# FFN up-projection moved to a three-term float32r split, with both layers' weights prepared at start-up and stored over attention scratch and unused stream slots

A Trainium2 kernel in raw Bass, reviewed for correctness before it was run.

## The reference

~~~python
import numpy as np
import os as _os
import jax
import jax.numpy as jnp
def _softmax(x, axis=-1):
    return jax.nn.softmax(x, axis=axis)
def _gelu(x):
    return jax.nn.gelu(x, approximate=True)
def _silu(x):
    return jax.nn.silu(x)
def _sigmoid(x):
    return jax.nn.sigmoid(x)
def _layernorm(x, axis=-1, eps=1e-05):
    m = jnp.mean(x, axis=axis, keepdims=True)
    v = jnp.var(x, axis=axis, keepdims=True)
    return (x - m) / jnp.sqrt(v + eps)
def _scatter_add(tgt, idx, src, axis=0):
    return tgt.at[idx].add(src)
def _segment_sum(src, seg, n):
    return jax.ops.segment_sum(src, seg, n)
kernel_name = 'mk_seq_postln_d1_jaxref_r8_7fd003'
def setup_inputs(seed: int=0):
    np.random.seed(seed)
    _w = jnp.asarray
    def _L0_attn_setup():
        import jax, jax.numpy as jnp
        import numpy as np
        D_MODEL = 128
        NUM_HEADS = 16
        HEAD_DIM = D_MODEL // NUM_HEADS
        DILATION = 2
        SEGMENT = 128
        OFFSET = 0
        key = jax.random.key(seed)
        x = jax.random.normal(key, (4, 1024, D_MODEL), dtype=jnp.float32)
        return {'x': x}
    _L0_attn_in = _L0_attn_setup()
    def _L0_ffn_setup():
        import jax, jax.numpy as jnp
        import numpy as np
        DIM = 128
        DEPTH = 2
        HEADS = 8
        DIM_HEAD = 64
        WINDOW = 64
        INNER = HEADS * DIM_HEAD
        HID = int(DIM * 4 * 2 / 3)
        B, N = (2, 1024)
        QK_SCALE = 8.0
        def shift_token(t):
            t1, t2 = jnp.split(t, 2, axis=-1)
            t2 = jnp.pad(t2, ((0, 0), (1, 0), (0, 0)))[:, :-1]
            return jnp.concatenate([t1, t2], axis=-1)
        def l2norm(t):
            return t / jnp.clip(jnp.linalg.norm(t, axis=-1, keepdims=True), 1e-12)
        def rotate_half(x):
            x1, x2 = jnp.split(x, 2, axis=-1)
            return jnp.concatenate([-x2, x1], axis=-1)
        def rotary_xpos(q, k):
            n = q.shape[-2]
            half_idx = jnp.arange(0, DIM_HEAD, 2, dtype=jnp.float32)
            inv_freq = 1.0 / 10000.0 ** (half_idx / DIM_HEAD)
            t = jnp.arange(n, dtype=jnp.float32)
            freqs = t[:, None] * inv_freq[None, :]
            freqs = jnp.concatenate([freqs, freqs], axis=-1)
            base = (half_idx + 0.4 * DIM_HEAD) / (1.4 * DIM_HEAD)
            power = (t - n // 2) / float(WINDOW // 2)
            scale = base[None, :] ** power[:, None]
            scale = jnp.concatenate([scale, scale], axis=-1)
            cos, sin = (jnp.cos(freqs), jnp.sin(freqs))
            q = q * cos * scale + rotate_half(q) * sin * scale
            k = k * cos / scale + rotate_half(k) * sin / scale
            return (q, k)
        def local_attention(q, k, v):
            b, h, n, d = q.shape
            w = n // WINDOW
            bq = q.reshape(b, h, w, WINDOW, d) * QK_SCALE
            bk = k.reshape(b, h, w, WINDOW, d)
            bv = v.reshape(b, h, w, WINDOW, d)
            def look_around(t):
                p = jnp.pad(t, ((0, 0), (0, 0), (1, 0), (0, 0), (0, 0)))
                return jnp.concatenate([p[:, :, :w], p[:, :, 1:]], axis=3)
            bk, bv = (look_around(bk), look_around(bv))
            bt = jnp.arange(n).reshape(w, WINDOW)
            btp = jnp.pad(bt, ((1, 0), (0, 0)), constant_values=-1)
            btk = jnp.concatenate([btp[:w], btp[1:]], axis=1)
            sim = jnp.einsum('bhwid,bhwjd->bhwij', bq, bk)
            i = bt[:, :, None]
            j = btk[:, None, :]
            mask = (i < j) | (i > j + WINDOW) | (j == -1)
            sim = jnp.where(mask, -jnp.finfo(sim.dtype).max, sim)
            attn = jax.nn.softmax(sim, axis=-1)
            out = jnp.einsum('bhwij,bhwjd->bhwid', attn, bv)
            return out.reshape(b, h, n, d)
        def _layer(x, wqkv, qs, ksc, wo, lg, lb, w1, b1, w2, b2):
            b, n, _ = x.shape
            h = shift_token(x)
            qkv = h @ wqkv
            q, k, v = jnp.split(qkv, 3, axis=-1)
            to_heads = lambda t: t.reshape(b, n, HEADS, DIM_HEAD).transpose(0, 2, 1, 3)
            q, k, v = (to_heads(q), to_heads(k), to_heads(v))
            q = l2norm(q) * qs
            k = l2norm(k) * ksc
            q, k = rotary_xpos(q, k)
            o = local_attention(q, k, v)
            o = o.transpose(0, 2, 1, 3).reshape(b, n, INNER)
            x = x + o @ wo
            h = shift_token(x)
            mu = h.mean(-1, keepdims=True)
            var = h.var(-1, keepdims=True)
            h = (h - mu) / jnp.sqrt(var + 1e-05) * lg + lb
            h = h @ w1 + b1
            a, g = jnp.split(h, 2, axis=-1)
            h = a * jax.nn.gelu(g, approximate=False)
            x = x + h @ w2 + b2
            return x
        key = jax.random.key(seed)
        ks = jax.random.split(key, 6)
        return {'x': jax.random.normal(ks[0], (B, N, DIM), jnp.float32), 'wqkv': jax.random.normal(ks[1], (DEPTH, DIM, 3 * INNER), jnp.float32) * 0.02, 'q_scale': jnp.ones((DEPTH, DIM_HEAD), jnp.float32), 'k_scale': jnp.ones((DEPTH, DIM_HEAD), jnp.float32), 'wo': jax.random.normal(ks[2], (DEPTH, INNER, DIM), jnp.float32) * 0.02, 'ln_g': jnp.ones((DEPTH, DIM), jnp.float32), 'ln_b': jnp.zeros((DEPTH, DIM), jnp.float32), 'w1': jax.random.normal(ks[3], (DEPTH, DIM, 2 * HID), jnp.float32) * 0.02, 'b1': jnp.zeros((DEPTH, 2 * HID), jnp.float32), 'w2': jax.random.normal(ks[4], (DEPTH, HID, DIM), jnp.float32) * 0.02, 'b2': jnp.zeros((DEPTH, DIM), jnp.float32)}
    _L0_ffn_in = _L0_ffn_setup()
    _d = {'L0_attn_x': _L0_attn_in['x'], 'L0_ffn_wqkv': _L0_ffn_in['wqkv'], 'L0_ffn_q_scale': _L0_ffn_in['q_scale'], 'L0_ffn_k_scale': _L0_ffn_in['k_scale'], 'L0_ffn_wo': _L0_ffn_in['wo'], 'L0_ffn_ln_g': _L0_ffn_in['ln_g'], 'L0_ffn_ln_b': _L0_ffn_in['ln_b'], 'L0_ffn_w1': _L0_ffn_in['w1'], 'L0_ffn_b1': _L0_ffn_in['b1'], 'L0_ffn_w2': _L0_ffn_in['w2'], 'L0_ffn_b2': _L0_ffn_in['b2']}
    _x0 = _d['L0_attn_x']
    _d['L0_attn_x'] = jax.random.normal(jax.random.fold_in(jax.random.key(seed), 1), (8, 256, 128), dtype=_x0.dtype)
    del _x0
    return _d
def reference(L0_attn_x, L0_ffn_wqkv, L0_ffn_q_scale, L0_ffn_k_scale, L0_ffn_wo, L0_ffn_ln_g, L0_ffn_ln_b, L0_ffn_w1, L0_ffn_b1, L0_ffn_w2, L0_ffn_b2):
    def _L0_attn_ref(x):
        import jax, jax.numpy as jnp
        import numpy as np
        D_MODEL = 128
        NUM_HEADS = 16
        HEAD_DIM = D_MODEL // NUM_HEADS
        DILATION = 2
        SEGMENT = 128
        OFFSET = 0
        b, n, d = x.shape
        n_seg = n // SEGMENT
        k = SEGMENT // DILATION
        local_idx = OFFSET + DILATION * jnp.arange(k)
        global_idx = SEGMENT * jnp.arange(n_seg)[:, None] + local_idx[None, :]
        xs = x[:, global_idx, :]
        qh = xs.reshape(b, n_seg, k, NUM_HEADS, HEAD_DIM)
        scale = 1.0 / jnp.sqrt(jnp.asarray(HEAD_DIM, dtype=xs.dtype))
        scores = jnp.einsum('bsqhd,bskhd->bshqk', qh, qh) * scale
        attn = jax.nn.softmax(scores, axis=-1)
        seg_out = jnp.einsum('bshqk,bskhd->bsqhd', attn, qh)
        a_os = seg_out.reshape(b, n_seg * k, d)
        idx = jnp.broadcast_to(global_idx.reshape(-1), (b, n_seg * k))
        a_denoms = a_os.sum(axis=-1)
        def mix(o_b, den_b, idx_b):
            sums = jnp.zeros((n,), o_b.dtype).at[idx_b].add(den_b)
            alphas = den_b / sums[idx_b]
            return jnp.zeros((n, d), o_b.dtype).at[idx_b].add(o_b * alphas[:, None])
        return jax.vmap(mix)(a_os, a_denoms, idx)
    def _L0_ffn_ref(x, wqkv, q_scale, k_scale, wo, ln_g, ln_b, w1, b1, w2, b2):
        import jax, jax.numpy as jnp
        import numpy as np
        DIM = 128
        DEPTH = 2
        HEADS = 8
        DIM_HEAD = 64
        WINDOW = 64
        INNER = HEADS * DIM_HEAD
        HID = int(DIM * 4 * 2 / 3)
        B, N = (2, 1024)
        QK_SCALE = 8.0
        def shift_token(t):
            t1, t2 = jnp.split(t, 2, axis=-1)
            t2 = jnp.pad(t2, ((0, 0), (1, 0), (0, 0)))[:, :-1]
            return jnp.concatenate([t1, t2], axis=-1)
        def l2norm(t):
            return t / jnp.clip(jnp.linalg.norm(t, axis=-1, keepdims=True), 1e-12)
        def rotate_half(x):
            x1, x2 = jnp.split(x, 2, axis=-1)
            return jnp.concatenate([-x2, x1], axis=-1)
        def rotary_xpos(q, k):
            n = q.shape[-2]
            half_idx = jnp.arange(0, DIM_HEAD, 2, dtype=jnp.float32)
            inv_freq = 1.0 / 10000.0 ** (half_idx / DIM_HEAD)
            t = jnp.arange(n, dtype=jnp.float32)
            freqs = t[:, None] * inv_freq[None, :]
            freqs = jnp.concatenate([freqs, freqs], axis=-1)
            base = (half_idx + 0.4 * DIM_HEAD) / (1.4 * DIM_HEAD)
            power = (t - n // 2) / float(WINDOW // 2)
            scale = base[None, :] ** power[:, None]
            scale = jnp.concatenate([scale, scale], axis=-1)
            cos, sin = (jnp.cos(freqs), jnp.sin(freqs))
            q = q * cos * scale + rotate_half(q) * sin * scale
            k = k * cos / scale + rotate_half(k) * sin / scale
            return (q, k)
        def local_attention(q, k, v):
            b, h, n, d = q.shape
            w = n // WINDOW
            bq = q.reshape(b, h, w, WINDOW, d) * QK_SCALE
            bk = k.reshape(b, h, w, WINDOW, d)
            bv = v.reshape(b, h, w, WINDOW, d)
            def look_around(t):
                p = jnp.pad(t, ((0, 0), (0, 0), (1, 0), (0, 0), (0, 0)))
                return jnp.concatenate([p[:, :, :w], p[:, :, 1:]], axis=3)
            bk, bv = (look_around(bk), look_around(bv))
            bt = jnp.arange(n).reshape(w, WINDOW)
            btp = jnp.pad(bt, ((1, 0), (0, 0)), constant_values=-1)
            btk = jnp.concatenate([btp[:w], btp[1:]], axis=1)
            sim = jnp.einsum('bhwid,bhwjd->bhwij', bq, bk)
            i = bt[:, :, None]
            j = btk[:, None, :]
            mask = (i < j) | (i > j + WINDOW) | (j == -1)
            sim = jnp.where(mask, -jnp.finfo(sim.dtype).max, sim)
            attn = jax.nn.softmax(sim, axis=-1)
            out = jnp.einsum('bhwij,bhwjd->bhwid', attn, bv)
            return out.reshape(b, h, n, d)
        def _layer(x, wqkv, qs, ksc, wo, lg, lb, w1, b1, w2, b2):
            b, n, _ = x.shape
            h = shift_token(x)
            qkv = h @ wqkv
            q, k, v = jnp.split(qkv, 3, axis=-1)
            to_heads = lambda t: t.reshape(b, n, HEADS, DIM_HEAD).transpose(0, 2, 1, 3)
            q, k, v = (to_heads(q), to_heads(k), to_heads(v))
            q = l2norm(q) * qs
            k = l2norm(k) * ksc
            q, k = rotary_xpos(q, k)
            o = local_attention(q, k, v)
            o = o.transpose(0, 2, 1, 3).reshape(b, n, INNER)
            x = x + o @ wo
            h = shift_token(x)
            mu = h.mean(-1, keepdims=True)
            var = h.var(-1, keepdims=True)
            h = (h - mu) / jnp.sqrt(var + 1e-05) * lg + lb
            h = h @ w1 + b1
            a, g = jnp.split(h, 2, axis=-1)
            h = a * jax.nn.gelu(g, approximate=False)
            x = x + h @ w2 + b2
            return x
        for l in range(DEPTH):
            x = _layer(x, wqkv[l], q_scale[l], k_scale[l], wo[l], ln_g[l], ln_b[l], w1[l], b1[l], w2[l], b2[l])
        return x
    x = L0_attn_x
    x = _layernorm(x + _L0_attn_ref(x), axis=-1)
    x = _layernorm(x + _L0_ffn_ref(x, L0_ffn_wqkv, L0_ffn_q_scale, L0_ffn_k_scale, L0_ffn_wo, L0_ffn_ln_g, L0_ffn_ln_b, L0_ffn_w1, L0_ffn_b1, L0_ffn_w2, L0_ffn_b2), axis=-1)
    return x
_drawn_inputs = setup_inputs
def setup_inputs(seed=0):
    import zlib
    import numpy as np
    out = dict(_drawn_inputs(seed))
    spreads = {'L0_ffn_q_scale': (1.0, 0.6),
     'L0_ffn_k_scale': (1.0, 0.6),
     'L0_ffn_ln_g': (1.0, 0.6),
     'L0_ffn_ln_b': (0.0, 0.8),
     'L0_ffn_b1': (0.0, 0.8),
     'L0_ffn_b2': (0.0, 0.456)}
    factors = {'L0_ffn_wqkv': 3.314, 'L0_ffn_wo': 3.306, 'L0_ffn_w1': 6.216, 'L0_ffn_w2': 6.114}
    for name, (base, spread) in spreads.items():
        noise = np.random.default_rng([zlib.crc32(name.encode()), seed]).standard_normal(out[name].shape)
        drawn = base * np.exp(spread * noise) if base else spread * noise
        out[name] = jnp.asarray(drawn.astype(out[name].dtype))
    for name, factor in factors.items():
        out[name] = (out[name] * factor).astype(out[name].dtype)
    return out
~~~

## The kernel before

This version passed the check below.

Parts that the change does not touch are left out, as marked.

~~~python
from contextlib import ExitStack
import concourse.bass as bass
from concourse import mybir
ALU = mybir.AluOpType
ACT = mybir.ActivationFunctionType
AX = mybir.AxisListType
F32 = mybir.dt.float32
F32R = mybir.dt.float32r
BF16 = mybir.dt.bfloat16
P = 128
BATCH, SEQ, DIM = 8, 256, 128
TILES = SEQ // P
DEPTH, HEADS, DH, WINDOW = 2, 8, 64, 64
INNER = HEADS * DH
BLOCKS = INNER // P
HID = int(DIM * 4 * 2 / 3)
CHUNK = -(-HID // 3)
CHUNKS = [(c * CHUNK, min(CHUNK, HID - c * CHUNK)) for c in range(3)]
STEPS = DEPTH * BATCH
QK_SCALE = 8.0
A_HEADS, A_DH = 16, 8
A_KEYS = 64
A_PAIRS = A_HEADS // 2
EPS = 1e-5
MASKED = -1e30
NORM_FLOOR = 1e-24
# ... lines 27 to 51 left out
def build(nc, x, wqkv, q_scale, k_scale, wo, ln_g, ln_b, w1, b1, w2, b2,
          c_rotary, c_mask, c_ident, c_group, out):
    with ExitStack() as ctx:
        def sb(name, shape, dt=F32):
            return ctx.enter_context(nc.sbuf_tensor(name, shape, dt))
        def psum(name, shape):
            return ctx.enter_context(nc.psum_tensor(name, shape, F32))
        def sem(name):
            return ctx.enter_context(nc.semaphore(name))
# ... lines 61 to 67 left out
        SLOT = [4 * (h % 2) + h // 2 for h in range(HEADS)]
# ... lines 69 to 71 left out
        mask_bf = sb("mask_bf", [P, TILES, P], BF16)
        rot_const = sb("rot_const", [P, TILES, 4, DH])
        rot_tab = sb("rot_tab", [P, DEPTH, TILES, 4, DH])
        head_scale = sb("head_scale", [P, DEPTH, 2, DH])
        group = sb("group", [P, 4])
        minus_half = sb("minus_half", [P, 16])
        table_use = sb("table_use", [P, 1])
        wqkv_sb = sb("wqkv_sb", [P, DEPTH, 3, INNER])
        wqkv_hi = sb("wqkv_hi", [P, DEPTH, 3, INNER], F32R)
        wqkv_lo = sb("wqkv_lo", [P, DEPTH, 3, INNER], F32R)
        wo_sb = sb("wo_sb", [P, DEPTH, BLOCKS, DIM])
        w2_sb = sb("w2_sb", [CHUNK, DEPTH, 3, DIM])
        w1_sb = sb("w1_sb", [P, 2 * HID])
        ln_gb = sb("ln_gb", [P, 2])
        b1_sb = sb("b1_sb", [CHUNK, 2, 3])
        b2_sb = sb("b2_sb", [P, DIM])
        X = sb("X", [P, (DEPTH + 1) * BATCH, TILES, DIM])
        a_x = sb("a_x", [P, BATCH, 2, DIM])
        a_xv = sb("a_xv", [P, BATCH, 2, DIM])
        a_in = sb("a_in", [P, DIM])
        a_xT = sb("a_xT", [P, P])
        a_xTg = sb("a_xTg", [P, 2, 4, A_KEYS])
        a_max = sb("a_max", [P, A_HEADS])
        a_dif = sb("a_dif", [P, A_HEADS, A_KEYS])
        a_exp = sb("a_exp", [P, A_HEADS, A_KEYS])
        a_expT = sb("a_expT", [P, A_PAIRS, P])
        a_v = sb("a_v", [P, 2, A_PAIRS, 2, A_DH + 1])
        a_o9 = sb("a_o9", [P, BATCH, A_HEADS, A_DH + 1])
        a_rec = sb("a_rec", [P, BATCH, A_HEADS])
        a_o = sb("a_o", [P, BATCH, A_HEADS, A_DH])
        a_den = sb("a_den", [P, BATCH])
        a_rden = sb("a_rden", [P, BATCH])
        a_alpha = sb("a_alpha", [P, BATCH])
        a_y = sb("a_y", [P, BATCH, DIM])
        a_st = sb("a_st", [P, BATCH, 2, 6])
        a_mv = sb("a_mv", [P, BATCH, 2, 2])
        a_ve = sb("a_ve", [P, BATCH, 2])
        a_rstd = sb("a_rstd", [P, BATCH, 2])
# ... lines 110 to 136 left out
        o_sb = sb("o_sb", [P, INNER])
        oT = sb("oT", [P, BLOCKS, P])
        x1_parts = sb("x1_parts", [P, TILES, 3, DIM // 2])
        x1 = x1_parts[:, :, ::2, :]
        h2 = x1_parts[:, :, 0:2, :].rearrange("p t s d -> p t (s d)")
        x1b = mask32
        h2n = sb("h2n", [P, TILES, DIM])
        st = sb("st", [P, TILES, 6])
        mv = sb("mv", [P, TILES, 2])
        ve = sb("ve", [P, TILES])
        rstd = sb("rstd", [P, TILES])
        h2T = sb("h2T", [P, SEQ])
        split = wqkv_sb[:, 0, :, :].rearrange("p k (c n) -> p (k c) n", n=SEQ)
        gelu, gated = split[0:CHUNK, 0:3, :], split[0:CHUNK, 3:6, :]
        split = wqkv_sb[:, 1, :, :].rearrange("p k (c t d) -> p (k c) t d", t=TILES, d=DIM)
        f_y, f_out = split[:, 0, :, :], split[:, 1, :, :]
        f_st = sb("f_st", [P, TILES, 6])
        f_mv = sb("f_mv", [P, TILES, 2])
        f_ve = sb("f_ve", [P, TILES])
        f_rstd = sb("f_rstd", [P, TILES])
        s_ax_first = sem("s_ax_first")
        s_ax = sem("s_ax")
        s_whi, s_wlo = sem("s_whi"), sem("s_wlo")
        s_const = sem("s_const")
        s_tab = sem("s_tab")
        s_wqkv = sem("s_wqkv")
        s_wts = sem("s_wts")
        s_ffnw = sem("s_ffnw")
        s_zero = sem("s_zero")
        s_table = sem("s_table")
        s_setup = sem("s_setup")
        s_bf = sem("s_bf")
        s_rot = sem("s_rot")
        s_ain = sem("s_ain")
        s_axT_ps = sem("s_axT_ps")
        s_axT = sem("s_axT")
# ... lines 173 to 205 left out
        s_ss, s_ssf, s_rnorm = sem2("s_ss"), sem2("s_ssf"), sem2("s_rnorm")
        s_qrot, s_krot, s_knorm = sem2("s_qrot"), sem2("s_krot"), sem2("s_knorm")
        s_qT_ps, s_kT_ps, s_qT, s_kT = sem2("s_qT_ps"), sem2("s_kT_ps"), sem2("s_qT"), sem2("s_kT")
        s_s_ps = sem2("s_s_ps")
        s_sc8, s_smax, s_nbias = sem2("s_sc8"), sem2("s_smax"), sem2("s_nbias")
        s_pa, s_pb = sem2("s_pa"), sem2("s_pb")
        s_paT_ps, s_pbT_ps, s_paT, s_pbT = sem2("s_paT_ps"), sem2("s_pbT_ps"), sem2("s_paT"), sem2("s_pbT")
        s_o_ps, s_rsum, s_o = sem2("s_o_ps"), sem2("s_rsum"), sem2("s_o")
        s_oT_ps, s_oT, s_wo_ps, s_x1 = sem2("s_oT_ps"), sem2("s_oT"), sem2("s_wo_ps"), sem2("s_x1")
        s_h2 = sem("s_h2")
        s_x1b = sem("s_x1b")
        s_st, s_mv, s_ve, s_rstd, s_h2n = sem("s_st"), sem("s_mv"), sem("s_ve"), sem("s_rstd"), sem("s_h2n")
        s_h2T_ps, s_h2T = sem("s_h2T_ps"), sem("s_h2T")
        s_params = sem("s_params")
        s_w1_ps, s_gelu, s_gated = ([sem(f"{n}{c}") for c in range(3)] for n in ("s_w1_ps", "s_gelu", "s_gated"))
        s_w2_ps = sem("s_w2_ps")
        s_fy, s_fst, s_fmv, s_fve, s_frstd, s_fout, s_fdma = (
            sem(n) for n in ("s_fy", "s_fst", "s_fmv", "s_fve", "s_frstd", "s_fout", "s_fdma"))
        def exists(n):
            return not isinstance(n, int) or 0 <= n < STEPS
        def layer(n):
            return n // BATCH
        def heads(ap):
            return ap.rearrange("p (h d) -> p h d", h=HEADS)
        shifted = (((slice(0, 64), slice(0, SEQ)), bank_v[0:64, 0:SEQ]),
                   ((slice(64, P), slice(1, SEQ)), bank_v[64:P, 0:SEQ - 1]))
        FULL = 3
        LAST_NORM = DEPTH * BATCH - BATCH + 3
        def walk(eng, body, first=-1):
            for u in range(first, FULL):
                body(u, False)
            with eng.Fori(FULL, LAST_NORM) as u:
                body(u, False)
            with eng.Fori(LAST_NORM, STEPS - 1) as u:
                body(u, True)
            for u in range(STEPS - 1, STEPS + 3):
                body(u, True)
        def ffn_weights(eng, l):
            eng.dma_start(w1_sb[:, :], w1[l]).then_inc(s_ffnw, 16)
            eng.dma_start(ln_gb[:, 0:1], ln_g[l].rearrange("(p o) -> p o", o=1)).then_inc(s_ffnw, 16)
            eng.dma_start(ln_gb[:, 1:2], ln_b[l].rearrange("(p o) -> p o", o=1)).then_inc(s_ffnw, 16)
            for half in range(2):
                for c, (at, size) in enumerate(CHUNKS):
                    eng.dma_start(b1_sb[0:size, half, c:c + 1],
                                  b1[l, half * HID + at:half * HID + at + size].rearrange("(p o) -> p o", o=1)
                                  ).then_inc(s_ffnw, 16)
            eng.dma_start(b2_sb[:, :], b2[l].partition_broadcast(P)).then_inc(s_ffnw, 16)
        FFN_DMAS = 10
        CONST_DMAS = 2
        TAB_DMAS = 4
        WTS_DMAS = 4
        A_HALF = BATCH // 2
        block = ctx.enter_context(nc.Block())
        @block.sync
        def _(sp):
            xq = x.rearrange("b (q two) d -> q b two d", two=2)
            sp.dma_start(a_x[:, 0:1, :, :], xq[:, 0:1]).then_inc(s_ax_first, 16)
            sp.dma_start(ident[:, :], c_ident).then_inc(s_const, 16)
            sp.dma_start(group[:, :], c_group).then_inc(s_const, 16)
            sp.dma_start(a_x[:, 1:BATCH, :, :], xq[:, 1:BATCH]).then_inc(s_ax, 16)
# ... lines 266 to 271 left out
            sp.dma_start(head_scale[:, :, 0, :], q_scale.partition_broadcast(P)).then_inc(s_tab, 16)
            sp.dma_start(head_scale[:, :, 1, :], k_scale.partition_broadcast(P)).then_inc(s_tab, 16)
            for l in range(DEPTH):
                sp.dma_start(wqkv_sb[:, l, :, :], wqkv[l].rearrange("p (k n) -> p k n", k=3)).then_inc(s_wqkv, 16)
            sp.dma_start(wo_sb[:, :, :, :].rearrange("p l k n -> p (l k) n"),
                         wo.rearrange("l (k p) n -> p (l k) n", p=P)).then_inc(s_wts, 16)
            for l in range(DEPTH):
                sp.dma_start(w2_sb[:, l, 0:2, :],
                             w2[l, 0:2 * CHUNK, :].rearrange("(c p) n -> p c n", p=CHUNK)).then_inc(s_wts, 16)
            sp.dma_start(w2_sb[0:HID - 2 * CHUNK, :, 2, :],
                         w2[:, 2 * CHUNK:HID, :].rearrange("l p n -> p l n")).then_inc(s_wts, 16)
            ffn_weights(sp, 0)
            def place_stream(half):
                part = slice(half * A_HALF, half * A_HALF + A_HALF)
                sp.wait_ge(s_axn, half + 1)
                for s in range(2):
                    for odd in range(2):
                        sp.dma_start(X[odd:P:2, part, s, :], a_xn[64 * s:64 * s + 64, part, odd, :]
                                     ).then_inc(s_ax_dma, 16)
                sp.wait_ge(s_ax_dma, 64 * half + 64)
                sp.sem_inc(x_ready, A_HALF)
            def count(value):
                return value if isinstance(value, int) else sp.to_reg(value)
            def body(n, norm):
                u, p, o, b = count(n - 1), count(n - 2), count(n - 3), n - 1 - LAST_NORM
# ... lines 297 to 304 left out
                    if exists(n - 3):
                        sp.wait_ge(s_o_ps[1], p)
                    sp.wait_ge(s_v[1], u)
                    sp.wait_ge(s_V0, V0_before)
                    sp.dma_start(V1[:, :], V1_next[:, :]).then_inc(s_vmix, 16)
                    sp.dma_start(Vmix[0:64, :], V1_next[0:64, :]).then_inc(s_vmix, 16)
                    sp.dma_start(Vmix[64:P, :], V0[64:P, :]).then_inc(s_vmix, 16)
                if isinstance(o, int) and o == BATCH:
                    sp.wait_ge(s_x1b, BATCH)
                    for c in range(3):
                        sp.wait_ge(s_gated[c], BATCH)
                    ffn_weights(sp, 1)
                if exists(o):
                    if exists(n - 4):
                        sp.wait_ge(s_h2n, o)
                    sp.wait_ge(s_x1[0], p)
                    sp.dma_start(x1_parts[0:1, 1, 1, :], x1_parts[P - 1:P, 0, 2, :]).then_inc(s_h2, 16)
                    sp.wait_ge(s_x1[1], p)
                    sp.dma_start(x1_parts[1:P, :, 1, :], x1_parts[0:P - 1, :, 2, :]).then_inc(s_h2, 16)
                if isinstance(o, int) and o == BATCH:
                    sp.wait_ge(s_ffnw, 32 * FFN_DMAS)
                if exists(o):
                    sp.sem_inc(s_params, 1)
                if exists(u):
                    if exists(p):
                        sp.wait_ge(s_o_ps[0], u)
                        sp.wait_ge(s_vmix, mixed_before)
                    sp.wait_ge(s_v[0], n)
                    sp.dma_start(V0[:, :], V0_next[:, :]).then_inc(s_V0, 16)
                if norm:
                    sp.wait_ge(s_fout, b + 1)
                    sp.dma_start(out_v[:, bass.ds(b, 1), :, :].rearrange("p o t d -> p (o t) d"), f_out[:, :, :]
                                 ).then_inc(s_fdma, 16)
            out_v = out.rearrange("b (t p) d -> p b t d", p=P)
            place_stream(0)
            sp.wait_ge(s_ffnw, 16 * FFN_DMAS)
            for n in range(FULL + 1):
                body(n, False)
# ... lines 343 to 353 left out
        def _(pool):
            pool.wait_ge(s_tab, 16 * TAB_DMAS)
            for l in range(DEPTH):
                for t in range(TILES):
                    for kind in range(4):
                        scale = head_scale[:, l, kind // 2, :]
                        table, to = rot_const[:, t, kind, :], rot_tab[:, l, t, kind, :]
                        if kind % 2:
                            scale, table, to = (a.rearrange("p (s d) -> p s d", s=2) for a in (scale, table, to))
                            scale = scale[:, ::-1, :]
                        nc.gpsimd.tensor_tensor(to, table, scale, ALU.mult).then_inc(s_rot, 1)
            for l in range(DEPTH):
                pool.wait_ge(s_whi, l + 1)
                nc.gpsimd.tensor_tensor(wqkv_lo[:, l, :, :], wqkv_sb[:, l, :, :], wqkv_hi[:, l, :, :].bitcast(F32),
                                        ALU.subtract).then_inc(s_wlo, 1)
            pool.wait_ge(s_setup, 5)
            def a_power(half):
                part = slice(half * A_HALF, half * A_HALF + A_HALF)
                pool.wait_ge(s_ave, half + 1)
                nc.gpsimd.tensor_tensor(a_rstd[:, part, :].rearrange("p b i -> p (b i)"),
                                        a_ve[:, part, :].rearrange("p b i -> p (b i)"),
                                        minus_half[:, 0:2 * A_HALF], ALU.pow).then_inc(s_arstd, 1)
            def add_rotated(n, t, which):
                pool.wait_ge((s_q_rotd, s_k_rotd)[which][t], n + 1)
                if which == 0 and exists(n - 1):
                    pool.wait_ge(s_qT_ps[t], n)
                nc.gpsimd.tensor_tensor((qrot, krot)[which][t][:, :], rot_c[t][:, which, :], rot_s[t][:, which, :],
                                        ALU.add).then_inc((s_qrot, s_krot)[which][t], 1)
            def normalize_k(n, t):
                pool.wait_ge(s_ssf[t], n + 1)
                if exists(n - 1):
                    pool.wait_ge(s_sc8[t], n)
                nc.gpsimd.tensor_tensor(rnorm[t][:, :], ssf[:, :], minus_half[:, :], ALU.pow).then_inc(s_rnorm[t], 1)
                pool.wait_ge(s_rnorm[t], n + 1)
                pool.wait_ge(s_krot[t], n + 1)
                if exists(n - 1):
                    pool.wait_ge(s_kT_ps[t], n)
                nc.gpsimd.tensor_tensor(heads(knorm[t][:, :]), heads(krot[t][:, :]),
                                        rnorm[t][:, HEADS:].unsqueeze(2).broadcast_to([P, HEADS, DH]), ALU.mult
                                        ).then_inc(s_knorm[t], 1)
            def body(u, norm):
                o, b = u - 2, u - LAST_NORM
                if exists(u):
# ... lines 397 to 401 left out
                if norm:
                    pool.wait_ge(s_fve, b + 1)
                    nc.gpsimd.tensor_tensor(f_rstd[:, :], f_ve[:, :], minus_half[:, 0:TILES], ALU.pow
                                            ).then_inc(s_frstd, 1)
                if exists(o):
                    pool.wait_ge(s_ve, o + 1)
                    nc.gpsimd.tensor_tensor(rstd[:, :], ve[:, :], minus_half[:, 0:TILES], ALU.pow).then_inc(s_rstd, 1)
                if exists(u):
                    add_rotated(u, 1, 1)
                if exists(o):
                    pool.wait_ge(s_x1[0], o + 1)
                    pool.wait_ge(s_x1[1], o + 1)
                    pool.wait_ge(s_params, o + 1)
                    if exists(o - 1):
                        pool.wait_ge(x_ready, BATCH + o)
                    halves = "p (s d) -> p s d"
                    nc.gpsimd.tensor_tensor(x1b[:, :, :].rearrange("p t (s d) -> p t s d", s=2), x1,
                                            b2_sb[:, :].rearrange(halves, s=2).unsqueeze(1).broadcast_to(
                                                [P, TILES, 2, DIM // 2]), ALU.add).then_inc(s_x1b, 1)
                if exists(u):
                    normalize_k(u, 1)
            a_power(0)
            body(0, False)
            body(1, False)
            a_power(1)
            walk(pool, body, 2)
        @block.tensor
        def _(pe):
            def a_transpose(b):
                pe.wait_ge(s_ain, b + 1)
                if exists(b - 1):
                    pe.wait_ge(s_axTg, b)
                nc.tensor.transpose(bank_q[:, 0:P], a_in[:, :], ident[:, :]).then_inc(s_axT_ps, 1)
            def a_scores(b):
                pe.wait_ge(s_axT, b + 1)
                pe.wait_ge(s_axTg, b + 1)
# ... lines 438 to 447 left out
            def a_values(b):
                pe.wait_ge(s_aexp, b + 1)
                for half, bank in ((0, bank_t0), (1, bank_t1)):
                    if exists(b - 1):
# ... lines 452 to 461 left out
                for half in range(2):
                    pe.wait_ge(s_aT[half], b + 1)
                    for pair in range(4 * half, 4 * half + 4):
                        for s in range(2):
                            last = nc.tensor.matmul(
                                bank_o[64 * s:64 * s + 64, 18 * pair:18 * pair + 18],
                                a_expT[:, pair, 64 * s:64 * s + 64],
                                a_v[:, s, pair, :, :].rearrange("p h d -> p (h d)"), start=True, stop=True)
                last.then_inc(s_ao_ps, 1)
            pe.wait_ge(s_const, 16 * CONST_DMAS)
            pe.wait_ge(s_setup, 5)
# ... lines 473 to 628 left out
            def transpose_h2(n):
                pe.wait_ge(s_h2n, n + 1)
                pe.wait_ge(s_k_sq[1], (n + 3) if exists(n + 2) else STEPS)
                for t in range(TILES):
                    last = nc.tensor.transpose(bank_k[:, P * t:P * t + P], h2n[:, t, :], ident[:, :])
                last.then_inc(s_h2T_ps, 1)
            def ffn_up(n, c):
                at, size = CHUNKS[c]
                if c == 0:
                    pe.wait_ge(s_params, n + 1)
                    pe.wait_ge(s_h2T, n + 1)
                if c == 2 and exists(n + 3):
                    pe.wait_ge(s_hT, n + 4)
                else:
                    pe.wait_ge((s_q_sq[1], s_k_sq[1], s_v[1])[c], (n + 3) if exists(n + 2) else STEPS)
                if exists(n - 1):
                    pe.wait_ge(s_gated[c], n)
                bank = (bank_q, bank_k, bank_v)[c]
                for half in range(2):
                    last = nc.tensor.matmul(bank[0:size, SEQ * half:SEQ * half + SEQ],
                                            w1_sb[:, half * HID + at:half * HID + at + size], h2T[:, :],
                                            start=True, stop=True)
                last.then_inc(s_w1_ps[c], 1)
            def ffn_down(n):
                if exists(n + 1):
                    pe.wait_ge(s_o[1], n + 2)
                else:
                    pe.wait_ge(s_x1[1], STEPS)
                for t in range(TILES):
                    for c, (at, size) in enumerate(CHUNKS):
                        pe.wait_ge(s_gated[c], n + 1)
                        last = nc.tensor.matmul(bank_o[:, DIM * t:DIM * t + DIM],
                                                gated[0:size, c, P * t:P * t + P],
                                                w2_sb[0:size, bass.ds(layer(n), 1), c, :].rearrange("p o n -> p (o n)"),
                                                start=(c == 0), stop=(c == 2))
                last.then_inc(s_w2_ps, 1)
            def body(u, norm):
                p, o, f = u - 1, u - 2, u - 3
                if exists(p):
# ... lines 668 to 704 left out
                    project(u, 1, 2)
                if exists(p):
                    transpose_p(p, 0, 0)
                    transpose_p(p, 0, 1)
                if exists(u + 1):
                    transpose_h(u + 1)
                if exists(p):
                    scores(p, 1)
                    attend(p, 0)
            pe.wait_ge(s_wlo, DEPTH)
            pe.wait_ge(s_bf, 2)
            pe.wait_ge(s_wts, 16 * WTS_DMAS)
            walk(pe, body)
        @block.scalar
        def _(act):
            def a_exps(b):
                act.wait_ge(s_adif, b + 1)
                if exists(b - 1):
                    act.wait_ge(s_aT_ps[1], b)
                nc.scalar.activation(a_exp[:, :, :], a_dif[:, :, :], ACT.Exp, scale=A_DH ** -0.5).then_inc(s_aexp, 1)
            def a_copy(b):
                for half, bank in ((0, bank_t0), (1, bank_t1)):
                    act.wait_ge(s_aT_ps[half], b + 1)
                    if exists(b - 1):
                        act.wait_ge(s_ao_ps, b)
                    nc.scalar.activation(a_expT[:, 4 * half:4 * half + 4, :].rearrange("p a b -> p (a b)"), bank,
                                         ACT.Copy).then_inc(s_aT[half], 1)
            a_exps(0)
            a_copy(0)
            a_exps(1)
            for l in range(DEPTH):
                act.wait_ge(s_wqkv, 16 * DEPTH)
                nc.scalar.activation(wqkv_hi[:, l, :, :], wqkv_sb[:, l, :, :], ACT.Copy).then_inc(s_whi, 1)
            with act.Fori(1, BATCH - 1) as b:
                a_copy(b)
                a_exps(b + 1)
            a_copy(BATCH - 1)
            def squares_of(n, t, which):
                rotd, done = ((s_q_rotd, s_q_sq), (s_k_rotd, s_k_sq))[which]
                act.wait_ge(rotd[t], n + 1)
                if t == 1:
                    act.wait_ge(s_ss[0], n + 1)
                elif exists(n - 1):
                    act.wait_ge(s_ss[1], n)
                nc.scalar.activation(squares[:, which, :], (bank_q, bank_k)[which][:, :], ACT.Square
                                     ).then_inc(done[t], 1)
            def exps(n, t, half):
                act.wait_ge(s_nbias[t], n + 1)
                if half == 0 and exists(n - 1):
                    act.wait_ge(s_pbT_ps[t], n)
                for h in range(4 * half, 4 * half + 4):
                    last = nc.scalar.activation(probs[t][:, h, :], bank_s[:, half, P * (h % 4):P * (h % 4) + P],
# ... lines 757 to 759 left out
            def copy_qT(n):
                act.wait_ge(s_qT_ps[1], n + 1)
                nc.scalar.activation(qT[1][:, :, :].rearrange("p a b -> p (a b)"), bank_t0[:, :], ACT.Copy
                                     ).then_inc(s_qT[1], 1)
            def copy_oT(n, t):
                act.wait_ge(s_oT_ps[t], n + 1)
                if t == 1:
                    act.wait_ge(s_wo_ps[0], n + 1)
                elif exists(n - 1):
                    act.wait_ge(s_wo_ps[1], n)
                nc.scalar.activation(oT[:, :, :].rearrange("p a b -> p (a b)"), bank_t0 if t else bank_o, ACT.Copy
                                     ).then_inc(s_oT[t], 1)
            def copy_v(n, t):
                act.wait_ge(s_v_ps[t], n + 1)
                if exists(n - 1):
                    act.wait_ge(s_vmix if t else s_V0, 48 * n if t else 16 * n)
                nc.scalar.activation((V0_next, V1_next)[t][:, :], bank_v, ACT.Copy).then_inc(s_v[t], 1)
            def gelu_of(n, chunks):
                for c in chunks:
                    size = CHUNKS[c][1]
                    act.wait_ge(s_w1_ps[c], n + 1)
                    if exists(n - 1):
                        act.wait_ge(s_gated[c], n)
                    nc.scalar.activation(gelu[0:size, c, :], (bank_q, bank_k, bank_v)[c][0:size, SEQ:2 * SEQ],
                                         ACT.Gelu, bias=b1_sb[0:size, 1, c:c + 1]).then_inc(s_gelu[c], 1)
            def copy_pT(n, t, half):
                bank = (bank_t0, bank_t1)[half if t else 1 - half]
                act.wait_ge((s_paT_ps, s_pbT_ps)[half][t], n + 1)
                if t == 1:
                    act.wait_ge(s_o_ps[0], n + 1)
                elif exists(n - 1):
                    act.wait_ge(s_o_ps[1], n)
                nc.scalar.activation(probsT[:, 4 * half:4 * half + 4, :].rearrange("p a b -> p (a b)"), bank, ACT.Copy
                                     ).then_inc((s_paT, s_pbT)[half][t], 1)
            def load_table(function, uses_before):
                if not isinstance(uses_before, int) or uses_before > 0:
                    act.wait_ge(s_table, uses_before)
                nc.scalar.activation(table_use[:, :], minus_half[:, 0:1], function).then_inc(s_table, 1)
            def round_hT(n):
                act.wait_ge(s_hT_ps, n + 1)
                if exists(n - 1):
                    act.wait_ge(s_v_ps[1], n)
                for to, src in shifted:
                    last = nc.scalar.activation(hT_hi[to], src, ACT.Copy)
                last.then_inc(s_hT_hi, 1)
            def body(u, norm):
                p, o, f = u - 1, u - 2, u - 3
                if exists(f):
# ... lines 808 to 830 left out
                if exists(p):
                    copy_pT(p, 0, 0)
                    copy_pT(p, 0, 1)
                if exists(u + 1):
                    round_hT(u + 1)
                if exists(p):
                    exps(p, 1, 0)
                    copy_oT(p, 0)
                    exps(p, 1, 1)
                if exists(o):
                    load_table(ACT.Gelu, 2 * o)
            act.wait_ge(s_setup, 5)
            walk(act, body)
        @block.vector
        def _(dve):
            def a_even_tokens(b):
                if exists(b - 1):
                    dve.wait_ge(s_axT_ps, b)
                nc.vector.tensor_scalar(a_in[:, :], a_x[:, bass.ds(b, 1), 0, :].rearrange("p o d -> p (o d)"),
                                        1.0, None, ALU.mult).then_inc(s_ain, 1)
            def a_transposed(b):
                dve.wait_ge(s_axT_ps, b + 1)
                if exists(b - 1):
                    dve.wait_ge(s_as, b)
                nc.vector.tensor_copy(a_xT[:, :], bank_q[:, 0:P]).then_inc(s_axT, 1)
# ... lines 856 to 861 left out
            def a_softmax(b):
# ... lines 863 to 866 left out
                if exists(b - 1):
                    dve.wait_ge(s_aexp, b)
                nc.vector.tensor_tensor(a_dif[:, :, :].rearrange("p (g m) j -> p g m j", g=4), scores,
                                        a_max[:, :].rearrange("p (g m) -> p g m", g=4).unsqueeze(3
                                                              ).broadcast_to([P, 4, 4, A_KEYS]), ALU.subtract
                                        ).then_inc(s_adif, 1)
            def a_values(b):
                if exists(b - 1):
                    dve.wait_ge(s_ao_ps, b)
                for half in range(2):
                    rows = slice(64 * half, 64 * half + 64)
# ... lines 878 to 883 left out
            def a_output(b):
                dve.wait_ge(s_ao_ps, b + 1)
                nc.vector.tensor_scalar(a_o9[:, bass.ds(b, 1), :, :].rearrange("p o h d -> p (o h d)"),
                                        bank_o[:, 0:A_HEADS * (A_DH + 1)], 1.0, None, ALU.mult).then_inc(s_ao9, 1)
            def a_shares(half):
                part = slice(half * A_HALF, half * A_HALF + A_HALF)
# ... lines 890 to 893 left out
                nc.vector.tensor_tensor(a_o[:, part, :, :], a_o9[:, part, :, 0:A_DH],
                                        a_rec[:, part, :].unsqueeze(3).broadcast_to([P, A_HALF, A_HEADS, A_DH]),
                                        ALU.mult).then_inc(s_ao, 1)
                dve.wait_ge(s_ao, n)
                flat = a_o[:, part, :, :].rearrange("p b h d -> p b (h d)")
                nc.vector.tensor_reduce(a_den[:, part], flat, AX.X, ALU.add).then_inc(s_aden, 1)
                dve.wait_ge(s_aden, n)
                nc.vector.reciprocal(a_rden[:, part], a_den[:, part]).then_inc(s_arden, 1)
                dve.wait_ge(s_arden, n)
                nc.vector.tensor_tensor(a_alpha[:, part], a_den[:, part], a_rden[:, part], ALU.mult).then_inc(s_aalpha, 1)
                dve.wait_ge(s_aalpha, n)
                for b in range(half * A_HALF, half * A_HALF + A_HALF):
# ... lines 906 to 998 left out
            def scale_of_q(n, t):
# ... lines 1000 to 1002 left out
                nc.vector.tensor_scalar(sc8[t][:, :].rearrange("p (odd j) -> p odd j", odd=2),
                                        rnorm[t][:, 0:HEADS].rearrange("p (j odd) -> p odd j", odd=2),
                                        QK_SCALE, None, ALU.mult).then_inc(s_sc8[t], 1)
            def row_max(n, t):
                dve.wait_ge(s_s_ps[t], n + 1)
# ... lines 1008 to 1011 left out
                nc.vector.scalar_tensor_tensor(nbias[t][:, :], smax[t][:, :], -1.0, sc8[t][:, :],
                                               ALU.mult, ALU.mult).then_inc(s_nbias[t], 1)
            def copy_qT(n):
                dve.wait_ge(s_qT_ps[0], n + 1)
# ... lines 1016 to 1060 left out
            def statistics(n):
# ... lines 1062 to 1070 left out
                dve.wait_ge(s_mv, n + 1)
                nc.vector.tensor_tensor(ve[:, :], ve[:, :], mv[:, :, 1], ALU.add).then_inc(s_ve, 1)
            def normalize_h2(n):
                dve.wait_ge(s_rstd, n + 1)
                if exists(n - 1):
                    dve.wait_ge(s_h2T_ps, n)
                for t in range(TILES):
                    last = nc.vector.tensor_scalar(h2n[:, t, :], h2[:, t, :], mv[:, t, 0:1], rstd[:, t:t + 1],
                                                   ALU.subtract, ALU.mult)
                last.then_inc(s_h2n, 1)
            def copy_h2T(n):
                dve.wait_ge(s_params, n + 1)
                dve.wait_ge(s_h2T_ps, n + 1)
                if exists(n - 1):
                    dve.wait_ge(s_w1_ps[2], n)
                nc.vector.tensor_scalar(h2T[:, :], bank_k[:, 0:SEQ], ln_gb[:, 0:1], ln_gb[:, 1:2],
                                        ALU.mult, ALU.add).then_inc(s_h2T, 1)
            def gate(n):
                for c, (at, size) in enumerate(CHUNKS):
                    dve.wait_ge(s_gelu[c], n + 1)
                    if exists(n - 1):
                        dve.wait_ge(s_w2_ps, n)
                    nc.vector.scalar_tensor_tensor(gated[0:size, c, :], (bank_q, bank_k, bank_v)[c][0:size, 0:SEQ],
                                                   b1_sb[0:size, 0, c:c + 1], gelu[0:size, c, :],
                                                   ALU.add, ALU.mult).then_inc(s_gated[c], 1)
            def add_ffn(n):
                dve.wait_ge(s_w2_ps, n + 1)
                dve.wait_ge(s_x1b, n + 1)
                nc.vector.tensor_tensor(X[:, bass.ds(n + BATCH, 1), :, :].rearrange("p o t d -> p (o t) d"),
                                        bank_o[:, 0:SEQ].rearrange("p (t d) -> p t d", t=TILES), x1b[:, :, :], ALU.add
                                        ).then_inc(x_ready, 1)
            def norm_statistics(b):
# ... lines 1103 to 1106 left out
                nc.vector.tensor_tensor(f_y[:, :, :], X[:, bass.ds(b, 1), :, :].rearrange(whole),
                                        X[:, bass.ds(b + STEPS, 1), :, :].rearrange(whole), ALU.add).then_inc(s_fy, 1)
                dve.wait_ge(s_fy, b + 1)
                for t in range(TILES):
# ... lines 1111 to 1117 left out
                dve.wait_ge(s_fmv, b + 1)
                nc.vector.tensor_tensor(f_ve[:, :], f_ve[:, :], f_mv[:, :, 1], ALU.add).then_inc(s_fve, 1)
            def norm_output(b):
                dve.wait_ge(s_frstd, b + 1)
# ... lines 1122 to 1126 left out
                last.then_inc(s_fout, 1)
            def body(u, norm):
                p, o, f, b = u - 1, u - 2, u - 3, u - LAST_NORM
                if exists(o):
# ... lines 1131 to 1177 left out
                if norm:
                    norm_output(b)
            dve.wait_ge(s_rot, DEPTH * TILES * 4)
            body(-1, False)
            body(0, False)
# ... lines 1183 to 1188 left out
_INS = ["L0_attn_x", "L0_ffn_wqkv", "L0_ffn_q_scale", "L0_ffn_k_scale", "L0_ffn_wo", "L0_ffn_ln_g",
        "L0_ffn_ln_b", "L0_ffn_w1", "L0_ffn_b1", "L0_ffn_w2", "L0_ffn_b2"]
_OUTS = [((BATCH, SEQ, DIM), "float32")]
def kernel(**inputs):
# ... lines 1193 to 1199 left out
    for name, a in named:
        a = _np.ascontiguousarray(a)
        arrays[f"in_{name}_dram"] = a
        args.append(nc.dram_tensor(f"in_{name}_dram", a.shape, _mybir.dt.from_np(a.dtype), kind="ExternalInput").ap())
    for i, (shape, dtype) in enumerate(_OUTS):
        dt = _mybir.dt.from_np(_np.dtype(dtype))
        args.append(nc.dram_tensor(f"out_{i}_dram", shape, dt, kind="ExternalOutput").ap())
# ... lines 1207 to 1211 left out
~~~

## The change

The FFN up-projection stops using plain fp32 matmuls. `w1` and the normalised activations `h2T` are each split into a float32r high part and a residual low part, and three float32r products are accumulated in PSUM (hi·hi, hi·lo, lo·hi), as the QKV projection already does. Both layers' raw `w1` are loaded into the last six slots of `X`, which the stream reaches only late. ScalarE and GpSimd split them during start-up, and layer 1's pair is copied over layer 0's at the layer change. To pay for the space, the split weights and activations reuse the bytes of the first attention's `a_dif`, `a_exp`, `a_expT` and `a_xTg`.

~~~diff
--- before.py
+++ after.py
@@ -80,22 +80,17 @@
         wqkv_hi = sb("wqkv_hi", [P, DEPTH, 3, INNER], F32R)
         wqkv_lo = sb("wqkv_lo", [P, DEPTH, 3, INNER], F32R)
         wo_sb = sb("wo_sb", [P, DEPTH, BLOCKS, DIM])
         w2_sb = sb("w2_sb", [CHUNK, DEPTH, 3, DIM])
-        w1_sb = sb("w1_sb", [P, 2 * HID])
         ln_gb = sb("ln_gb", [P, 2])
         b1_sb = sb("b1_sb", [CHUNK, 2, 3])
         b2_sb = sb("b2_sb", [P, DIM])
         X = sb("X", [P, (DEPTH + 1) * BATCH, TILES, DIM])
         a_x = sb("a_x", [P, BATCH, 2, DIM])
         a_xv = sb("a_xv", [P, BATCH, 2, DIM])
         a_in = sb("a_in", [P, DIM])
         a_xT = sb("a_xT", [P, P])
-        a_xTg = sb("a_xTg", [P, 2, 4, A_KEYS])
         a_max = sb("a_max", [P, A_HEADS])
-        a_dif = sb("a_dif", [P, A_HEADS, A_KEYS])
-        a_exp = sb("a_exp", [P, A_HEADS, A_KEYS])
-        a_expT = sb("a_expT", [P, A_PAIRS, P])
         a_v = sb("a_v", [P, 2, A_PAIRS, 2, A_DH + 1])
         a_o9 = sb("a_o9", [P, BATCH, A_HEADS, A_DH + 1])
         a_rec = sb("a_rec", [P, BATCH, A_HEADS])
         a_o = sb("a_o", [P, BATCH, A_HEADS, A_DH])
@@ -145,19 +140,33 @@
         mv = sb("mv", [P, TILES, 2])
         ve = sb("ve", [P, TILES])
         rstd = sb("rstd", [P, TILES])
         h2T = sb("h2T", [P, SEQ])
+        last_steps = X[:, (DEPTH + 1) * BATCH - 6:(DEPTH + 1) * BATCH, :, :].rearrange("p (l n) t d -> p l (n t d)", l=2)
+        w1_raw = last_steps[:, :, 0:2 * HID]
         split = wqkv_sb[:, 0, :, :].rearrange("p k (c n) -> p (k c) n", n=SEQ)
         gelu, gated = split[0:CHUNK, 0:3, :], split[0:CHUNK, 3:6, :]
         split = wqkv_sb[:, 1, :, :].rearrange("p k (c t d) -> p (k c) t d", t=TILES, d=DIM)
         f_y, f_out = split[:, 0, :, :], split[:, 1, :, :]
         f_st = sb("f_st", [P, TILES, 6])
         f_mv = sb("f_mv", [P, TILES, 2])
         f_ve = sb("f_ve", [P, TILES])
         f_rstd = sb("f_rstd", [P, TILES])
+        with ExitStack() as first:
+            def sb_first(name, shape):
+                return first.enter_context(nc.sbuf_tensor(name, shape, F32))
+            a_dif = sb_first("a_dif", [P, A_HEADS, A_KEYS])
+            a_exp = sb_first("a_exp", [P, A_HEADS, A_KEYS])
+            a_expT = sb_first("a_expT", [P, A_PAIRS, P])
+            a_xTg = sb_first("a_xTg", [P, 2, 4, A_KEYS])
+        w1_hi, w1_lo, w1_next_hi, w1_next_lo = (
+            sb(name, [P, 2 * HID], F32R) for name in ("w1_hi", "w1_lo", "w1_next_hi", "w1_next_lo"))
+        h2T_hi = sb("h2T_hi", [P, SEQ], F32R)
+        h2T_lo = sb("h2T_lo", [P, SEQ], F32R)
         s_ax_first = sem("s_ax_first")
         s_ax = sem("s_ax")
         s_whi, s_wlo = sem("s_whi"), sem("s_wlo")
+        s_w1, s_w1_hi, s_w1_lo = sem("s_w1"), sem("s_w1_hi"), sem("s_w1_lo")
         s_const = sem("s_const")
         s_tab = sem("s_tab")
         s_wqkv = sem("s_wqkv")
         s_wts = sem("s_wts")
@@ -214,9 +223,9 @@
         s_oT_ps, s_oT, s_wo_ps, s_x1 = sem2("s_oT_ps"), sem2("s_oT"), sem2("s_wo_ps"), sem2("s_x1")
         s_h2 = sem("s_h2")
         s_x1b = sem("s_x1b")
         s_st, s_mv, s_ve, s_rstd, s_h2n = sem("s_st"), sem("s_mv"), sem("s_ve"), sem("s_rstd"), sem("s_h2n")
-        s_h2T_ps, s_h2T = sem("s_h2T_ps"), sem("s_h2T")
+        s_h2T_ps, s_h2T_full, s_h2T_hi, s_h2T = (sem(n) for n in ("s_h2T_ps", "s_h2T_full", "s_h2T_hi", "s_h2T"))
         s_params = sem("s_params")
         s_w1_ps, s_gelu, s_gated = ([sem(f"{n}{c}") for c in range(3)] for n in ("s_w1_ps", "s_gelu", "s_gated"))
         s_w2_ps = sem("s_w2_ps")
         s_fy, s_fst, s_fmv, s_fve, s_frstd, s_fout, s_fdma = (
@@ -240,18 +249,17 @@
                 body(u, True)
             for u in range(STEPS - 1, STEPS + 3):
                 body(u, True)
         def ffn_weights(eng, l):
-            eng.dma_start(w1_sb[:, :], w1[l]).then_inc(s_ffnw, 16)
             eng.dma_start(ln_gb[:, 0:1], ln_g[l].rearrange("(p o) -> p o", o=1)).then_inc(s_ffnw, 16)
             eng.dma_start(ln_gb[:, 1:2], ln_b[l].rearrange("(p o) -> p o", o=1)).then_inc(s_ffnw, 16)
             for half in range(2):
                 for c, (at, size) in enumerate(CHUNKS):
                     eng.dma_start(b1_sb[0:size, half, c:c + 1],
                                   b1[l, half * HID + at:half * HID + at + size].rearrange("(p o) -> p o", o=1)
                                   ).then_inc(s_ffnw, 16)
             eng.dma_start(b2_sb[:, :], b2[l].partition_broadcast(P)).then_inc(s_ffnw, 16)
-        FFN_DMAS = 10
+        FFN_DMAS = 9
         CONST_DMAS = 2
         TAB_DMAS = 4
         WTS_DMAS = 4
         A_HALF = BATCH // 2
@@ -280,8 +288,10 @@
                              w2[l, 0:2 * CHUNK, :].rearrange("(c p) n -> p c n", p=CHUNK)).then_inc(s_wts, 16)
             sp.dma_start(w2_sb[0:HID - 2 * CHUNK, :, 2, :],
                          w2[:, 2 * CHUNK:HID, :].rearrange("l p n -> p l n")).then_inc(s_wts, 16)
             ffn_weights(sp, 0)
+            for l in range(DEPTH):
+                sp.dma_start(w1_raw[:, l, :], w1[l]).then_inc(s_w1, 16)
             def place_stream(half):
                 part = slice(half * A_HALF, half * A_HALF + A_HALF)
                 sp.wait_ge(s_axn, half + 1)
                 for s in range(2):
@@ -313,17 +323,20 @@
                     sp.wait_ge(s_x1b, BATCH)
                     for c in range(3):
                         sp.wait_ge(s_gated[c], BATCH)
                     ffn_weights(sp, 1)
+                    sp.wait_ge(s_w1_lo, DEPTH)
+                    for to, src in ((w1_hi, w1_next_hi), (w1_lo, w1_next_lo)):
+                        sp.dma_start(to[:, :].bitcast(F32), src[:, :].bitcast(F32)).then_inc(s_ffnw, 16)
                 if exists(o):
                     if exists(n - 4):
                         sp.wait_ge(s_h2n, o)
                     sp.wait_ge(s_x1[0], p)
                     sp.dma_start(x1_parts[0:1, 1, 1, :], x1_parts[P - 1:P, 0, 2, :]).then_inc(s_h2, 16)
                     sp.wait_ge(s_x1[1], p)
                     sp.dma_start(x1_parts[1:P, :, 1, :], x1_parts[0:P - 1, :, 2, :]).then_inc(s_h2, 16)
                 if isinstance(o, int) and o == BATCH:
-                    sp.wait_ge(s_ffnw, 32 * FFN_DMAS)
+                    sp.wait_ge(s_ffnw, 16 * (2 * FFN_DMAS + 2))
                 if exists(o):
                     sp.sem_inc(s_params, 1)
                 if exists(u):
                     if exists(p):
@@ -421,8 +434,11 @@
                 if exists(u):
                     normalize_k(u, 1)
             a_power(0)
             body(0, False)
+            for l, (hi, lo) in enumerate(((w1_hi, w1_lo), (w1_next_hi, w1_next_lo))):
+                pool.wait_ge(s_w1_hi, l + 1)
+                nc.gpsimd.tensor_tensor(lo[:, :], w1_raw[:, l, :], hi[:, :].bitcast(F32), ALU.subtract).then_inc(s_w1_lo, 1)
             body(1, False)
             a_power(1)
             walk(pool, body, 2)
         @block.tensor
@@ -644,11 +660,12 @@
                 if exists(n - 1):
                     pe.wait_ge(s_gated[c], n)
                 bank = (bank_q, bank_k, bank_v)[c]
                 for half in range(2):
-                    last = nc.tensor.matmul(bank[0:size, SEQ * half:SEQ * half + SEQ],
-                                            w1_sb[:, half * HID + at:half * HID + at + size], h2T[:, :],
-                                            start=True, stop=True)
+                    for i, (w, h) in enumerate(((w1_hi, h2T_hi), (w1_hi, h2T_lo), (w1_lo, h2T_hi))):
+                        last = nc.tensor.matmul(bank[0:size, SEQ * half:SEQ * half + SEQ],
+                                                w[:, half * HID + at:half * HID + at + size], h[:, :],
+                                                start=(i == 0), stop=(i == 2))
                 last.then_inc(s_w1_ps[c], 1)
             def ffn_down(n):
                 if exists(n + 1):
                     pe.wait_ge(s_o[1], n + 2)
@@ -713,9 +730,12 @@
                     attend(p, 0)
             pe.wait_ge(s_wlo, DEPTH)
             pe.wait_ge(s_bf, 2)
             pe.wait_ge(s_wts, 16 * WTS_DMAS)
-            walk(pe, body)
+            for u in range(-1, FULL):
+                body(u, False)
+            pe.wait_ge(s_w1_lo, DEPTH)
+            walk(pe, body, FULL)
         @block.scalar
         def _(act):
             def a_exps(b):
                 act.wait_ge(s_adif, b + 1)
@@ -839,9 +859,15 @@
                     exps(p, 1, 1)
                 if exists(o):
                     load_table(ACT.Gelu, 2 * o)
             act.wait_ge(s_setup, 5)
-            walk(act, body)
+            body(-1, False)
+            act.wait_ge(s_w1, 16 * DEPTH)
+            act.wait_ge(s_aexp, BATCH)
+            act.wait_ge(s_ao_ps, BATCH)
+            for l, hi in enumerate((w1_hi, w1_next_hi)):
+                nc.scalar.activation(hi[:, :], w1_raw[:, l, :], ACT.Copy).then_inc(s_w1_hi, 1)
+            walk(act, body, 0)
         @block.vector
         def _(dve):
             def a_even_tokens(b):
                 if exists(b - 1):
@@ -1083,9 +1109,13 @@
                 dve.wait_ge(s_h2T_ps, n + 1)
                 if exists(n - 1):
                     dve.wait_ge(s_w1_ps[2], n)
                 nc.vector.tensor_scalar(h2T[:, :], bank_k[:, 0:SEQ], ln_gb[:, 0:1], ln_gb[:, 1:2],
-                                        ALU.mult, ALU.add).then_inc(s_h2T, 1)
+                                        ALU.mult, ALU.add).then_inc(s_h2T_full, 1)
+                dve.wait_ge(s_h2T_full, n + 1)
+                nc.vector.tensor_copy(h2T_hi[:, :], h2T[:, :]).then_inc(s_h2T_hi, 1)
+                dve.wait_ge(s_h2T_hi, n + 1)
+                nc.vector.tensor_tensor(h2T_lo[:, :], h2T[:, :], h2T_hi[:, :].bitcast(F32), ALU.subtract).then_inc(s_h2T, 1)
             def gate(n):
                 for c, (at, size) in enumerate(CHUNKS):
                     dve.wait_ge(s_gelu[c], n + 1)
                     if exists(n - 1):
~~~

## The check

The check is the build for the chip, then a run in the instruction-level simulator with its race detector on. The run must end, and the outputs must be finite and agree with the reference within bounds. The ways it can end:

A. it passes
B. a data race: two accesses to the same memory (SBUF, PSUM or DRAM) that nothing orders, a PSUM bank conflict among them
C. a semaphore race: a wait that different increments can meet, or an increment or clear that is not ordered with a wait and can change what the wait sees
D. deadlock or hang: instructions wait on each other for ever, whether the build finds the cycle, the simulator stops, or the run times out
E. NaN or inf turns up in an output or on the way
F. wrong values: finite, but they differ from the reference by more than the check allows
G. a read of memory that was never written or still holds another tile's data, or an access out of bounds
H. the build refuses the kernel: no space, an operand or instruction that the hardware rules do not allow, or a check of the builder such as low-precision accumulation
I. the chip stops the program with an error

## The review, before the run

**Overlay of the attention scratch.** The tensors under `first` take 4096 + 4096 + 4096 + 2048 = 14336 bytes per partition. The replacements take 4·2728 + 2·1024 = 12960 bytes, so they fit in the freed range, and `w1_sb` is gone as well.
- - `w1_hi` lands on `a_dif`, and `w1_next_hi` on `a_exp` and the first bytes of `a_expT`. ScalarE writes them after `act.wait_ge(s_aexp, BATCH)` and `act.wait_ge(s_ao_ps, BATCH)`. The second wait covers TensorE's last transposes of `a_exp` and its last matmuls on `a_expT`.
- `w1_lo` and `w1_next_lo` are written by GpSimd behind `s_w1_hi`, so they inherit both waits.
- `h2T_hi` and `h2T_lo` fall on `a_expT` and the start of `a_xTg`. VectorE writes them only after `s_h2T_ps`, far behind TensorE's attention phase.

**`w1_raw` in `X`.** It covers slots 18 to 23. Each layer gets 768 columns and uses 682.
- The first stream write there is `add_ffn(10)`, which waits on `s_w2_ps`.
- TensorE passes `pe.wait_ge(s_w1_lo, DEPTH)` before u = 3, so both splitting reads precede that write.
- `place_stream` writes slots 0 to 7 only.

**Start of use.** TensorE runs u = -1..2, waits for `s_w1_lo`, then calls `walk(pe, body, FULL)`, whose first range is empty. The call of `ffn_up` is not shown. Its waits (`s_hT` at n+4) and the Gelu table load one step earlier place it at f = u-3, first at u = 3, so the wait comes in time.

**Layer change.** Sync waits for `s_gated[c] >= 8` on all three chunks, so every matmul of step 7 on `w1_hi`/`w1_lo` is done before the copies. It then waits for `s_ffnw` and raises `s_params`, and `ffn_up(8)` waits for 9 on it.
- `ffn_weights` now issues 2 + 6 + 1 = 9 DMAs.
- Two calls plus two copies give 20·16 = 320, which equals `16 * (2 * FFN_DMAS + 2)`.

**Activations.** `copy_h2T` chains `s_h2T_full`, `s_h2T_hi` and `s_h2T`, with a wait on each producer. Reuse for step n waits for `s_w1_ps[2] >= n`, after the earlier matmuls have read both halves. That also closes VectorE's own reads of `h2T`, because TensorE waited for `s_h2T`.

**Deadlock.** ScalarE does `body(-1)`, then the high parts, then `walk(act, body, 0)`, so no step is lost or doubled. `s_ao_ps = 8` comes from TensorE's attention phase, which ends before its `walk` and waits on ScalarE only for the finished `a_exps` and `a_copy`. GpSimd's wait after `body(0)` is met, since ScalarE rounds the weights before its own `body(0)`. `s_w1` reaches 32 from two loads queued ahead of every wait shown on Sync.

**PSUM.** Each half's three products form one group with `start=(i == 0)`. The two groups follow one another and never interleave, so the second `start` clears written-bits only after the first group is complete. 256 fp32 columns per half fill one bank.

**Numerics.** Only lo·lo is dropped, as in the QKV projection. The subtraction reads the stored high part through `.bitcast(F32)`, so the residual matches it.

**Least trusted place: legality of the new float32r operands.**
- The stationary slices are 114 or 113 columns wide and start at columns such as 341, which is 1364 bytes. That is 4-byte aligned, as the Trainium skill's SBUF page on operand start alignment asks, but not 8-byte aligned. The moving count is 256 and outputs start at partition 0.
- The plain fp32 matmul already accepted these widths and offsets. Nothing shown demands even column counts for float32r.
- The copy into `w1_hi` goes through `.bitcast(F32)` on both sides. The skill's DMA page says a float32r destination counts as a cast, which only the GpSimd queue may do, so the bitcast is needed here. A builder that insists on a float32r producer could still object, although the copied bits are already rounded.

Five more semaphores should still fit, though part of the list is hidden.

Chances: A 0.70, B 0.06, C 0.02, D 0.03, E 0.01, F 0.03, G 0.02, H 0.12, I 0.01.

Forecast: A

## The result

The version passed the check.

## Which parts matter

Each of these was run through the same check:

- the change without its part at lines 717 to 1087 (from `walk(pe, body)`) of the kernel before: deadlocked ("DeadlockException: Deadlock detected! / simulate(): machine quiescent with 17 timeline(s) still parked — deadlock: /   core 0 I-113: parked on SemWait { wait: SyncWait { sync_type: semaphore, id: 208, ant_name: Some("s_o_ps1"), wait_mode: sem_ge_imm, wait_value: Some(1), wait_reg: None }, receive_overhead_ns: 0 }")

## Why

The check passed, so no ordering, count or build fault showed up in the full version. The reasons below are read from the code. One run with a part left out touches them.

**Producers of the split weights.** GpSimd's code order is `a_power(0)`, `body(0)`, then `pool.wait_ge(s_w1_hi, l + 1)` and the two subtractions, then `body(1)`. On ScalarE the two `ACT.Copy` instructions into `w1_hi` and `w1_next_hi` stand after `body(-1, False)` and before `walk(act, body, 0)`. GpSimd's `body(0)` waits for `s_ssf` in `normalize_k`. The lines that tie `s_ssf` to ScalarE's squares are left out, but if those squares come from ScalarE's own `body(0)`, both high parts are rounded before GpSimd reaches its wait.

The run without the part at lines 717 to 1087 reverts TensorE's split walk, ScalarE's rounding and the new end of `copy_h2T`. No printed line then raises `s_w1_hi`, so GpSimd stops ahead of `body(1)`. The run deadlocked.

The tool names a wait for `s_o_ps1` to reach 1, which TensorE's attention raises further on. Sync's `sp.wait_ge(s_o_ps[1], p)` asks for 1 at n = 3, and ScalarE's `copy_pT` asks for 1 at its step 1. The message does not say which engine is parked. The hidden TensorE lines leave the links between GpSimd's stop and that wait unproved.

**Shared bytes.** The new tensors need 4·2728 + 2·1024 = 12960 bytes, against 14336 freed. ScalarE writes only after `act.wait_ge(s_aexp, BATCH)` and `act.wait_ge(s_ao_ps, BATCH)`, when the first attention has made its last reads. GpSimd follows through `s_w1_hi`. VectorE writes `h2T_hi` and `h2T_lo` behind `s_h2T_ps`, which comes long after. TensorE's last transposes of `a_exp` are already covered on ScalarE, because `a_copy(BATCH - 1)` waited for both `s_aT_ps`. What the `s_ao_ps` wait adds is a direct guard for TensorE's last matmuls on `a_expT`, where `w1_next_lo` lands (dropping it was not run).

**Raw weights in X.** The stream's first write into slots 18 to 23 is `add_ffn(10)`, behind `s_w2_ps`. TensorE passes `pe.wait_ge(s_w1_lo, DEPTH)` before u = 3, so both splits have been read out by then.

**Counts.** `ffn_weights` now issues 2 + 6 + 1 = 9 DMAs. Sync's first wait on `s_ffnw` is 144, and the layer-change wait is 16·20 = 320. Leaving `FFN_DMAS` at 10 would make the first wait 160 against 144 available, and Sync would hang. Keeping `32 * FFN_DMAS` would ask for 288, which can be met with two DMAs still in flight (neither run).

**Layer change.** The copies into `w1_hi` and `w1_lo` follow `sp.wait_ge(s_gated[c], BATCH)` for all three chunks, so step 7's up-projection matmuls have finished. The ninth increment of `s_params` comes after the wait for 320, and `ffn_up(8)` waits for nine.

**Activations.** `copy_h2T` waits for `s_h2T_full` and then `s_h2T_hi`, and raises `s_h2T` last. TensorE therefore sees both halves complete. Reuse waits for `s_w1_ps[2]`.

**PSUM.** The half loop is outside and the three products are inside, with `start=(i == 0)`. Swapping the loops would open two groups in one bank. By the Trainium skill's PSUM page the second start would clear the first group's written-bits, and partial sums would be lost (not run).

**Not settled.** No run removes a single guard, so none is shown to be needed alone. The error of the split against plain fp32, or without one of its terms, was not run.

## On a chip

The pass shows neither how the chip rounds an fp32 value written as float32r by ScalarE or VectorE, nor how exact its float32r products are; nothing shown describes either. The same-engine read-after-write in `copy_h2T` is covered on a chip too, because the code waits on a semaphore between the steps, which the Trainium skill's VectorE page lists among the things that remove the stale read.

## The review in hindsight

The forecast of A was right. The step that decided it was following each shared byte and each count to a line: the 14336 against 12960 bytes with the `s_aexp` and `s_ao_ps` waits, the 20·16 = 320 match, and `s_gated[c]` before the layer-change copies.

The sentence "GpSimd's wait after `body(0)` is met, since ScalarE rounds the weights before its own `body(0)`" named the dependency that the run with a part left out bears on. With the rounding gone, among other lines, the kernel deadlocked.

The distrust fell on the legality of the float32r operands, at 0.12 for H. The build accepted the 113-column slices, the start at column 341 and the bitcast copy, so that doubt is closed for this check. The review was right to note that nothing shown demanded even column counts.

The remark that the split drops only lo·lo, "as in the QKV projection", gave no error figure. The pass says only that the result stays within bounds.

## What to carry to other kernels

When start-up scratch is handed over to later tensors, compare the byte totals and find, for each new writer, a wait that covers the last reader of the old tensor. When a DMA moves out of a counted group, recompute every wait on that semaphore with numbers. When a wait is added in the middle of an engine's start-up, place its producer in the other engine's code order: in the run with ScalarE's rounding and its neighbouring changes taken out, the kernel deadlocked. When one matmul becomes several accumulating ones, keep each group whole before the next start in that bank on the same 32-partition quadrants.
